# A change to a kernel

A Trainium2 kernel in raw Bass. Each change is traced through the code before it is run; then its result is given, and at the end why.

## The inputs

From the reference program:

~~~python
kernel_name = 'mk_hybrid_d1_jaxref_r8_850f54'
~~~

The reference program's inputs, by name, type and shape:

~~~text
L0_attn_a_x: float32 [2, 1024, 128]
L0_attn_a_norm_w: float32 [128]
L0_attn_a_in_w: float32 [512, 128]
L0_attn_a_in_b: float32 [512]
L0_attn_a_dwa_k: float32 [256, 1, 4]
L0_attn_a_dwa_b: float32 [256]
L0_attn_a_A: float32 [256, 16]
L0_attn_a_Bm: float32 [16, 256]
L0_attn_a_sym_k: float32 [256, 1, 9]
L0_attn_a_sym_b: float32 [256]
L0_attn_a_pw_w: float32 [256, 256]
L0_attn_a_pw_b: float32 [256]
L0_attn_a_ha_w: float32 [128, 256]
L0_attn_a_ha_b: float32 [128]
L0_attn_a_hb_w: float32 [128, 256]
L0_attn_a_hb_b: float32 [128]
L0_attn_a_fuse_w: float32 [256, 256]
L0_attn_a_fuse_b: float32 [256]
L0_attn_a_out_w: float32 [128, 256]
L0_attn_a_out_b: float32 [128]
L0_attn_b_qkv_w: float32 [384, 128]
L0_attn_b_qkv_b: float32 [384]
L0_attn_b_out_w: float32 [128, 128]
L0_attn_b_out_b: float32 [128]
L0_ffn_fast_b: float32 [16, 16]
L0_ffn_w_fc: float32 [512, 128]
L0_ffn_w_proj: float32 [128, 512]
L0_ffn_u: float32 [512, 16]
L0_ffn_v: float32 [16, 128]
L0_ffn_gate: float32 []
~~~

## The kernel

This version passes the check below. Parts that the changes do not touch are left out, as marked.

~~~python
from contextlib import ExitStack
import concourse.bass as bass
from concourse import mybir
F32 = mybir.dt.float32
BF16 = mybir.dt.bfloat16
ALU = mybir.AluOpType
ACT = mybir.ActivationFunctionType
AX = mybir.AxisListType
P = 128
B, L, D = 2, 1024, 128
NT = B * L // P
BT = L // P
CH = 512
NCH = B * L // CH
TC = CH // P
DI = 2 * D
KC = DI // P
DS = 16
DC = 4
KS = 9
PAD = 4
LP = L + 2 * PAD
HID = 512
KH = HID // P
RANK = 16
H, HD = 16, 8
QH = 4
GQ = H // QH
NQ = B * GQ
PARTS = 3
QK_ROWS = PARTS * PARTS * HD
SHIFT_ROW = QK_ROWS
ROWS = 96
NBUF = 3
VW = 32
EPS_LN, EPS_RMS = 1e-5, 1e-6
SCALE = float(HD) ** -0.5
STEPS = 2 * BT
NR = 3
NPB = 4
ORDER = "emememevm"
EBANKS = (0, 1, 3)
E_MORE = 24
MBANKS = (4, 5, 6, 7)
COPY_O_AFTER = 0
MS = ORDER.count("m")
HT = QH * TC
NU = 2 * HT
LEAD = 16
MQ = 2 * (NU + 2)
M0 = NU + LEAD
ROW_MAX_AT = 1
TURN_MAX_AT = 3
TURN_O_AT = 2
O_NUMBER = (TURN_O_AT * MS, (BT + TURN_O_AT) * MS + 2)
O_NUMBER_LAST = (TURN_O_AT * MS, NU - LEAD + 2)
O_LAST = M0 + (NQ - 1) * MQ + NU - LEAD + 3
STORED = 16 * 2 * PARTS
NEGATED = [NU + TURN_MAX_AT]
for n in range(NQ):
    for half in range(2):
        units = (half + 1) * NU - LEAD + TURN_MAX_AT * (n < NQ - 1)
        outputs = sum(units > at * MS for at in (TURN_O_AT, BT + TURN_O_AT))
        NEGATED.append(M0 + n * MQ + units + outputs + half)
PROJECT_AT = (11, 12)
SHIFT = 16 * PARTS
assert MQ % len(MBANKS) == 0 and M0 % len(MBANKS) == 0 and MS * BT == NU and LEAD % MS == 0
assert STEPS % NPB == 0 and QH * STEPS % len(EBANKS) == 1
IN_B, SYM_B, DWA_B, PW_B, HA_B, HB_B, FU_B, NORM, BQ, BK = 0, 4, 6, 8, 10, 11, 12, 14, 15, 16
NVEC = 17
TURN_MIX, TURN_F1, TURN_QKV, TURN_F2 = (NCH * i for i in range(4))
TOK_MIX, TOK_F1, TOK_V, TOK_AO, TOK_F2 = [0, 1, 2, 3], [4, 5, 7, 9], [6, 8, 10, 11], [12, 13, 14, 15], [16, 17, 18, 19]
VAR0 = (0, 1, 1 + NCH, 1 + 2 * NCH)
WIDE_IN = 0
IN_ORDER = [(0, 2), (0, 3), (1, 2), (1, 3), (0, 0), (0, 1), (1, 0), (1, 1)]
WIDE_Y = WIDE_IN + 4 * NCH
WIDE_F1 = WIDE_Y + KC * NCH
WIDE_QK = WIDE_F1 + KH * NCH
WIDE_F2 = WIDE_QK + 2 * NCH
def exp_bank(n0, e, last):
    if not last or e < E_MORE:
        return EBANKS[(n0 + e) % 3], 3
    ring = [EBANKS[(n0 + E_MORE + i) % 3] for i in range(3)] + [4, 5]
    return ring[(e - E_MORE) % 5], 3 if e < E_MORE + 5 else 5
def build(nc, ins, out):
    x_d, norm_w, in_w, in_b, dwa_k, dwa_b, A_d, Bm_d, sym_k, sym_b, pw_w, pw_b, ha_w, ha_b, hb_w, hb_b, \
        fuse_w, fuse_b, out_w, out_b, qkv_w, qkv_b, ao_w, ao_b, fb_d, wfc_d, wproj_d, u_d, v_d, gate_d = ins
    ctx = ExitStack()
    with ctx:
        def sb(name, shape, dt=F32):
            return ctx.enter_context(nc.sbuf_tensor(name, shape, dt))
        def sem(name):
            return ctx.enter_context(nc.semaphore(name))
# ... lines 94 to 114 left out
        aob_bc = sb("aob_bc", [P, D])
        ident = sb("ident", [P, P])
        vcol = sb("vcol", [P, NVEC])
        in_T = sb("in_T", [P, 4, D])
# ... lines 119 to 156 left out
        v_tok = us[:, :, :].rearrange("p b l -> p (b l)")[:, 0:NT * H * HD].rearrange("p (i d) -> p i d", i=NT)
        qt = [sb(f"qt{r}", [ROWS, 2, QH, CH], BF16)[:, :, :, :] for r in range(NBUF - 1)]
        kt = [sb(f"kt{r}", [ROWS, 2, QH, CH], BF16)[:, :, :, :] for r in range(NBUF - 1)]
        for i, buf in enumerate((qt, kt)):
            buf.append(val_h[0:ROWS, i * QH * L:(i + 1) * QH * L].rearrange("p (h j t) -> p h j t", h=2, j=QH))
        v4 = [sb(f"v4_{r}", [P, BT, QH, VW]) for r in range(NBUF)]
        ones_rows = xr[:, :, :].rearrange("p i d -> p (i d)").bitcast(BF16)[0:PARTS, :]
        pexp = [gate[:, 0, :, :], gate[:, 1, :, :], acc[:, 0, :, :], acc[:, 1, :, :]]
        pexp = [b.rearrange("p k l -> p (k l)").rearrange("p (j c) -> p j c", j=QH) for b in pexp]
        o_sb = sb("o_sb", [P, CH])
        o_rc = sb("o_rc", [P, TC, QH])
        attn = sb("attn", [P, NQ, HD, QH * BT])
        relu = gate_f[:, 0:NR * CH].rearrange("p (i c) -> p i c", i=NR)
        qk_r = gate_f[:, NR * CH:(NR + 2) * CH].rearrange("p (w c) -> p w c", w=2)
        attn_f = attn[:, :, :, :].rearrange("p n d w -> p (n d w)")
        qk_s = [attn_f[:, 0:PARTS * CH], gate_f[:, (NR + 2) * CH:(NR + 2 + PARTS) * CH]]
        qk_s = [b.bitcast(BF16).rearrange("p (w i c) -> p w i c", w=2, i=PARTS) for b in qk_s]
        u_rows = h[:, :, :].rearrange("p i d -> p (i d)").rearrange("p (b l) -> p b l", b=B)
        tap_bufs = [attn_f[:, i * CH:(i + 1) * CH] for i in range(4)]
        mx = sb("mx", [P, 2, HT, 2])
        mx_row = sb("mx_row", [P, HT])
        nm = sb("nm", [HT, P])
        nr = sb("nr", [HT, P])
        nm_s = sb("nm_s", [HT, PARTS, P], BF16)
        ps = [ctx.enter_context(nc.psum_tensor(f"ps{i}", [P, CH], F32)) for i in range(8)]
        def bank(i):
            return ps[i][:, :]
        def tap_buf(j):
            return tap_bufs[(j - 1) % 4]
        q_scr = nc.dram_tensor("q_scr", [PARTS, GQ * HD, NCH, QH, CH], BF16, kind="Internal").ap()
        k_scr = nc.dram_tensor("k_scr", [PARTS, GQ * HD, NCH, QH, CH], BF16, kind="Internal").ap()
        s_x = [sem(f"s_x{c}") for c in range(NCH)]
        s_w_in, s_w_taps, s_w_mix, s_vec = sem("s_w_in"), sem("s_w_taps"), sem("s_w_mix"), sem("s_vec")
        s_w_tern, s_w_ffn, s_w_att = sem("s_w_tern"), sem("s_w_ffn"), sem("s_w_att")
        ident_zero, ident_ready, pads_ready = sem("ident_zero"), sem("ident_ready"), sem("pads_ready")
        consts_ready, v4_zero, v4_ones = sem("consts_ready"), sem("v4_zero"), sem("v4_ones")
        dve_step, rc_ready, shift_step, xr_step = sem("dve_step"), sem("rc_ready"), sem("shift_step"), sem("xr_step")
        setup_mm, setup_ev, tern_ready, ua_ready = sem("setup_mm"), sem("setup_ev"), sem("tern_ready"), sem("ua_ready")
        us_in = [sem(f"us_in{b}") for b in range(B)]
        var_ready, std_ready, xn_ready = sem("var_ready"), sem("std_ready"), sem("xn_ready")
        xr_coef, xr_ready = sem("xr_coef"), sem("xr_ready")
        turn_mm, turned = sem("turn_mm"), sem("turned")
        wide_mm, wide_read = sem("wide_mm"), sem("wide_read")
        tok_mm, tok_read = sem("tok_mm"), sem("tok_read")
        u_mm, u_read, conv_done, silu_done = sem("u_mm"), sem("u_read"), sem("conv_done"), sem("silu_done")
        tap_ready, tap_added = sem("tap_ready"), sem("tap_added")
        sq_ready = sem("sq_ready")
        part0_ready, part1_ready, split_ready = sem("part0_ready"), sem("part1_ready"), sem("split_ready")
        scr_done = [sem(f"scr_done{i}") for i in range(2)]
        qk_in = [sem(f"qk_in{r}") for r in range(NBUF)]
        shift_in, v4_ready = sem("shift_in"), sem("v4_ready")
        exp_mm, exp_done, pv_mm = sem("exp_mm"), sem("exp_done"), sem("pv_mm")
        o_copied = sem("o_copied")
        m_mm, m_read, rows_ready, max_step = sem("m_mm"), sem("m_read"), sem("rows_ready"), sem("max_step")
        shift_split = sem("shift_split")
        attn_flat = sem("attn_flat")
        ao_biased, stored = sem("ao_biased"), sem("stored")
        x_src = x_d.rearrange("b (i p) d -> p (b i) d", p=P)
        out_dst = out.rearrange("b (i p) d -> p (b i) d", p=P)
        vectors = [(at, v.rearrange("(m p) -> m p", p=P)) for at, v in (
            (IN_B, in_b), (SYM_B, sym_b), (DWA_B, dwa_b), (PW_B, pw_b), (HA_B, ha_b), (HB_B, hb_b), (FU_B, fuse_b),
            (NORM, norm_w))]
        q_k_biases = [(at, qkv_b.rearrange("(a h w d) -> w a h d", a=1, w=3, d=HD)[w]) for at, w in ((BQ, 0), (BK, 1))]
        block = ctx.enter_context(nc.Block())
        @block.sync
        def _(sp):
            for c in range(NCH):
                sp.dma_start(x[:, TC * c:TC * c + TC, :], x_src[:, TC * c:TC * c + TC, :]).then_inc(s_x[c], 16)
            for at, v in vectors[5:]:
                sp.dma_start(vec_n[at:at + v.shape[0], :], v).then_inc(s_vec, 16)
            for at, v in q_k_biases:
                sp.dma_start(vec_n[at:at + 1, :].rearrange("a (h d) -> a h d", d=HD), v).then_inc(s_vec, 16)
            for dst, src in ((ksym[:, :, :], sym_k.rearrange("(k p) o t -> p k (o t)", p=P)),
                             (a_n[:, :, :], A_d.rearrange("(k p) s -> p k s", p=P)),
# ... lines 231 to 243 left out
            for b in range(B):
                sp.wait_ge(u_read, 2 * (b + 1))
                for t in range(DC):
                    at = PAD + 1 - t
                    sp.dma_start(us[32 * t:32 * t + 32, b, at:at + L],
                                 u_rows[32 * t:32 * t + 32, b, :]).then_inc(us_in[b], 16)
            def store_parts(c):
                for w, scr in ((0, q_scr), (1, k_scr)):
                    sp.wait_ge(split_ready, 2 * c + w + 1)
                    for i in range(PARTS):
                        sp.dma_start(scr[i, :, c, :, :].rearrange("x j t -> j x t"),
                                     qk_s[c % 2][:, w, i, :]).then_inc(scr_done[c % 2], 16)
            def load_quad(n):
                b, g = divmod(n, GQ)
                rows = slice(g * HD, (g + 1) * HD)
                for i in range(PARTS):
                    at = i * PARTS * HD
                    src = q_scr[i, rows, 2 * b:2 * b + 2, :, :].rearrange("d h j t -> d (h j t)")
                    dst = qt[n % NBUF][at:at + PARTS * HD, :, :, :].rearrange("x h j t -> x (h j t)")
                    sp.dma_start(dst, src.unsqueeze(0).broadcast_to([PARTS, HD, QH * L])).then_inc(qk_in[n % NBUF], 16)
                    src = k_scr[:, rows, 2 * b:2 * b + 2, :, :].rearrange("i d h j t -> i d (h j t)")
                    dst = kt[n % NBUF][at:at + PARTS * HD, :, :, :].rearrange("x h j t -> x (h j t)")
                    sp.dma_start(dst, src).then_inc(qk_in[n % NBUF], 16)
            def load_shift(hn):
                sp.wait_ge(shift_split, hn + 1)
                n, half = divmod(hn, 2)
                for i in range(PARTS):
                    dst = qt[n % NBUF][SHIFT_ROW + i:SHIFT_ROW + i + 1, half, :, :]
                    sp.dma_start(dst.rearrange("a j (k p) -> a (j k) p", p=P),
                                 nm_s[:, i, :]).then_inc(shift_in, 16)
            sp.wait_ge(consts_ready, 2 * NBUF + 1)
            for r in range(NBUF):
                sp.dma_start(kt[r][SHIFT_ROW:SHIFT_ROW + PARTS, :, :, :].rearrange("i h j t -> i (h j t)"),
                             ones_rows).then_inc(qk_in[r], 16)
            store_parts(0)
# ... lines 279 to 287 left out
            for n in range(NQ):
                if 1 <= n and n + 2 < NQ:
                    sp.wait_ge(exp_mm, STEPS * QH * n)
                    if n + 2 == GQ:
                        for i in range(2):
# ... lines 293 to 297 left out
            for c in range(NCH):
                sp.wait_ge(tok_read, TOK_F2[c] + 1)
                sp.dma_start(out_dst[:, TC * c:TC * c + TC, :], x[:, TC * c:TC * c + TC, :]).then_inc(stored, 16)
            sp.wait_ge(stored, 16 * NCH)
        @block.gpsimd
        def _(pool):
            pool.memset(ident[:, :], 0.0).then_inc(ident_zero, 1)
            pool.wait_ge(ident_zero, 1)
            pool.affine_select(out=ident[:, :], in_=ident[:, :], compare_op=ALU.not_equal, fill=1.0, base=0,
# ... lines 307 to 339 left out
            for r in range(NBUF):
                pool.memset(qt[r][64:ROWS, :, :, :].bitcast(F32), 0.0).then_inc(consts_ready, 1)
                pool.memset(kt[r][64:ROWS, :, :, :].bitcast(F32), 0.0).then_inc(consts_ready, 1)
            pool.wait_ge(consts_ready, 2 * NBUF)
            pool.memset(ones_rows, 1.0).then_inc(consts_ready, 1)
# ... lines 345 to 348 left out
            for c in range(NCH):
                tiles = slice(TC * c, TC * (c + 1))
                pool.wait_ge(xn_ready, NCH * 2 + c + 1)
                pool.tensor_tensor(x[:, tiles, :], x[:, tiles, :],
                                   aob_bc[:, :].unsqueeze(1).broadcast_to([P, TC, D]), ALU.add).then_inc(ao_biased, 1)
                for w in range(2):
                    pool.wait_ge(part1_ready, 2 * c + w + 1)
# ... lines 356 to 359 left out
            def quad_v(n):
                b, g = divmod(n, GQ)
                if n >= NBUF:
                    pool.wait_ge(pv_mm, STEPS * (n - NBUF + 1))
                src = v_tok[:, b * BT:(b + 1) * BT, :].rearrange("p c (j g d) -> p g c j d", g=GQ, d=HD)
                pool.tensor_copy(v4[n % NBUF][:, :, :, 0:HD], src[:, g, :, :, :]).then_inc(v4_ready, 1)
            def split_shift(hn):
                pool.wait_ge(m_read, NEGATED[hn] + 1)
                if hn:
                    pool.wait_ge(shift_in, hn * SHIFT)
                pool.tensor_copy(nm_s[:, 0, :], nm[:, :]).then_inc(shift_step, 1)
                pool.wait_ge(shift_step, hn * 3 + 1)
                pool.tensor_tensor(nr[:, :], nm[:, :], nm_s[:, 0, :], ALU.subtract).then_inc(shift_step, 1)
                pool.wait_ge(shift_step, hn * 3 + 2)
                pool.tensor_copy(nm_s[:, 1, :], nr[:, :]).then_inc(shift_step, 1)
                pool.wait_ge(shift_step, hn * 3 + 3)
                pool.tensor_tensor(nm_s[:, 2, :], nr[:, :], nm_s[:, 1, :], ALU.subtract).then_inc(shift_split, 1)
            for n in range(NBUF):
# ... lines 378 to 386 left out
        def _(act):
            act.dma_start(in_n[:, :, :], in_w.rearrange("(m p) d -> p m d", p=P)).then_inc(s_w_in, 16)
            for at, v in vectors[:5]:
                act.dma_start(vec_n[at:at + v.shape[0], :], v).then_inc(s_vec, 16)
            def root(f, lo, hi, k=0):
                act.activation(small[:, f, k + 1, lo:hi], small[:, f, k, lo:hi], ACT.Sqrt).then_inc(std_ready, 1)
            def turn_copy(i):
                c = i % NCH
                act.wait_ge(turn_mm, i + 1)
                act.activation(hT[:, c * CH:(c + 1) * CH], bank(i % 2), ACT.Copy).then_inc(turned, 1)
            def ev(k, dst, src, func=ACT.Copy, **kw):
                act.wait_ge(setup_mm, k)
                act.activation(dst, src, func, **kw).then_inc(setup_ev, 1)
            def flat(w):
                return w[:, :, :].rearrange("p m o -> p (m o)")
# ... lines 402 to 419 left out
            def causal_out(b):
                for q in range(2):
                    act.wait_ge(u_mm, 2 * b + q + 1)
                    act.activation(u_rows[:, b, q * CH:(q + 1) * CH], bank(6 + q), ACT.Copy).then_inc(u_read, 1)
            def tap(j):
                k, src = KC - 1, val[:, B - 1, KC - 1, j + CH:j + L]
                if j == 0:
                    act.activation(acc[:, B - 1, k, CH:L], src, ACT.Identity, scale=ksym[:, k, 0:1],
                                   bias=vcol[:, SYM_B + k:SYM_B + k + 1]).then_inc(tap_ready, 1)
                else:
                    if j > 4:
                        act.wait_ge(tap_added, j - 4)
                    act.activation(tap_buf(j), src, ACT.Identity, scale=ksym[:, k, j:j + 1]).then_inc(tap_ready, 1)
            def silu(b):
                for k in range(KC):
                    if (b, k) == (B - 1, KC - 1):
                        act.wait_ge(tap_added, KS - 1)
                        act.wait_ge(conv_done, 2 * KC * B - 1)
                    else:
                        act.wait_ge(conv_done, 2 * (KC * b + k + 1))
                    act.activation(acc[:, b, k, :], acc[:, b, k, :], ACT.Silu).then_inc(silu_done, 1)
# ... lines 441 to 479 left out
            def stds(f, c):
                act.wait_ge(var_ready, VAR0[f] + c + 1)
                root(f, TC * c, TC * (c + 1))
            def first_parts(c):
                for w in range(2):
                    i = WIDE_QK + 2 * c + w
                    act.wait_ge(wide_mm, i + 1)
                    if c >= 2:
                        act.wait_ge(scr_done[c % 2], STORED * (c // 2))
                    act.activation(qk_s[c % 2][:, w, 0, :], bank(2 + i % 4), ACT.Identity,
                                   bias=vcol[:, BQ + w:BQ + w + 1]).then_inc(part0_ready, 1)
            def second_parts(c):
                for w in range(2):
                    act.wait_ge(wide_read, WIDE_QK + 2 * c + w + 1)
                    act.activation(qk_s[c % 2][:, w, 1, :], qk_r[:, w, :], ACT.Copy).then_inc(part1_ready, 1)
            def rectify(c, wide0, sq0):
                for m in range(KH):
                    i, n = wide0 + KH * c + m, KH * c + m
                    act.wait_ge(wide_mm, i + 1)
                    if sq0 + n >= NR:
                        act.wait_ge(sq_ready, sq0 + n - NR + 1)
                    act.activation(relu[:, n % NR, :], bank(2 + i % 4), ACT.Relu).then_inc(wide_read, 1)
# ... lines 502 to 528 left out
            second_parts(3)
            def copy_o(hn, turned_at):
                act.wait_ge(pv_mm, hn * BT + BT)
                if turned_at is not None:
                    act.wait_ge(m_mm, turned_at)
                act.activation(o_sb[:, :], bank(2), ACT.Copy).then_inc(o_copied, 1)
            def quad(n0, trip, first, last):
                n = trip * NBUF + n0
                for s in range(STEPS):
                    if not (first and s < NPB):
                        act.wait_ge(pv_mm, n * STEPS + (s - NPB + 1))
                    for j in range(QH):
                        act.wait_ge(exp_mm, n * (STEPS * QH) + (s * QH + j + 1))
                        act.activation(pexp[s % NPB][:, j, :], bank(exp_bank(n0, s * QH + j, last)[0]), ACT.Exp,
                                       scale=SCALE).then_inc(exp_done, 1)
                        if s == 1 and j == COPY_O_AFTER and not first:
                            copy_o(n * 2 - 1, n * MQ + (M0 - MQ + O_NUMBER[1] + 1))
                        if s == BT + 1 and j == COPY_O_AFTER:
                            copy_o(n * 2, None if first else n * MQ + (M0 + O_NUMBER[0] + 1))
# ... lines 548 to 564 left out
        def _(dve):
            steps = [0]
            def settled(ins):
                steps[0] += 1
                ins.then_inc(dve_step, 1)
                dve.wait_ge(dve_step, steps[0])
# ... lines 571 to 583 left out
            def chunk_stats(f, c):
                stats(f, TC * c, TC * (c + 1))
            def norm(f, c):
                lo, hi = TC * c, TC * (c + 1)
                dve.wait_ge(std_ready, VAR0[f] + c + 1)
                settled(dve.reciprocal(small[:, f, 2, lo:hi], small[:, f, 1, lo:hi]))
                settled(dve.scalar_tensor_tensor(out=small[:, f, 3, lo:hi], in0=mv[:, f, lo:hi, 0], scalar=-1.0,
                                                 in1=small[:, f, 2, lo:hi], op0=ALU.mult, op1=ALU.mult))
                for i in range(lo, hi):
                    ins = dve.tensor_scalar(h[:, i, :], x[:, i, :], small[:, f, 2, i:i + 1],
                                            small[:, f, 3, i:i + 1], ALU.mult, ALU.add)
                    if i == hi - 1:
                        ins.then_inc(xn_ready, 1)
# ... lines 597 to 613 left out
            for c in range(NCH):
# ... lines 615 to 618 left out
                if c == 1:
                    dve.tensor_scalar(xr_c[:, :], small[:, 0, 4, :], 1.0, None, ALU.add).then_inc(xr_coef, 1)
                    dve.scalar_tensor_tensor(out=small[:, 0, 6, :], in0=mv[:, 0, :, 0], scalar=-1.0,
                                             in1=small[:, 0, 4, :], op0=ALU.mult, op1=ALU.mult).then_inc(xr_coef, 1)
# ... lines 623 to 631 left out
            dve.tensor_reduce(sc[:, 0, 0:KH], wfc, AX.X, ALU.add,
                              apply_absolute_value=True).then_inc(dve_step, 1)
            steps[0] += 1
            settled(dve.tensor_reduce(sc[:, 0, KH:KH + 1], wpr_n[:, :], AX.X, ALU.add, apply_absolute_value=True))
            dve.tensor_scalar(sc[:, 1, 0:KH], sc[:, 0, 0:KH], 1.0 / D, 1e-5, ALU.mult, ALU.max).then_inc(dve_step, 1)
            steps[0] += 1
            settled(dve.tensor_scalar(sc[:, 1, KH:KH + 1], sc[:, 0, KH:KH + 1], 1.0 / HID, 1e-5, ALU.mult, ALU.max))
            dve.tensor_scalar(sc[:, 2, :], sc[:, 1, :], 0.5, None, ALU.mult).then_inc(dve_step, 1)
            dve.tensor_scalar(sc[:, 3, :], sc[:, 1, :], -0.5, None, ALU.mult).then_inc(dve_step, 1)
            steps[0] += 2
            dve.wait_ge(dve_step, steps[0])
# ... lines 643 to 655 left out
            def conv(b, streams):
                tap = {}
                for j in range(KS):
                    for k, lo, w in streams:
                        src, dst = val[:, b, k, j + lo:j + lo + w], acc[:, b, k, lo:lo + w]
                        if j == 0:
                            ins = dve.tensor_scalar(dst, src, ksym[:, k, 0:1], vcol[:, SYM_B + k:SYM_B + k + 1],
                                                    ALU.mult, ALU.add)
                        else:
                            dve.wait_ge(dve_step, tap[k, lo])
                            ins = dve.scalar_tensor_tensor(out=dst, in0=src, scalar=ksym[:, k, j:j + 1], in1=dst,
                                                           op0=ALU.mult, op1=ALU.add)
                        if j < KS - 1:
                            steps[0] += 1
                            tap[k, lo] = steps[0]
                            ins.then_inc(dve_step, 1)
                        else:
                            ins.then_inc(conv_done, 2 * w // L)
            def gated(b):
                for q in range(2):
                    for m in range(KC):
                        i = WIDE_Y + (2 * b + q) * KC + m
                        dve.wait_ge(wide_mm, i + 1)
                        dve.scalar_tensor_tensor(out=gate[:, b, m, q * CH:(q + 1) * CH], in0=bank(2 + i % 4),
                                                 scalar=cb[:, m:m + 1], in1=gate[:, b, m, q * CH:(q + 1) * CH],
                                                 op0=ALU.add, op1=ALU.mult).then_inc(wide_read, 1)
            def mixed(c):
                dve.wait_ge(tok_mm, TOK_MIX[c] + 1)
                dve.wait_ge(xr_ready, TC * (c + 1))
                add_tokens(TOK_MIX, c, xr)
            def add_tokens(tok, c, base):
                tiles = slice(TC * c, TC * (c + 1))
                dve.tensor_tensor(x[:, tiles, :].rearrange("p i d -> p (i d)"), bank(6 + tok[c] % 2),
                                  base[:, tiles, :].rearrange("p i d -> p (i d)"), ALU.add).then_inc(tok_read, 1)
            dve.wait_ge(setup_ev, 1)
            dve.wait_ge(wide_read, WIDE_IN + 4)
# ... lines 692 to 698 left out
            def squares(c, wide0, tok):
                for m in range(KH):
                    i = wide0 + KH * c + m
                    dve.wait_ge(wide_read, i + 1)
                    if c >= 2 and m == 0:
                        dve.wait_ge(tok_mm, tok[c - 2] + 1)
                    r = relu[:, (KH * c + m) % NR, :]
                    dve.tensor_tensor(r2_buf[:, c % 2, m, :], r, r, ALU.mult).then_inc(sq_ready, 1)
            def take_tokens(tok, c):
                dve.wait_ge(tok_mm, tok[c] + 1)
                add_tokens(tok, c, x)
            def qkv_out(c):
                tiles = slice(TC * c, TC * (c + 1))
                for w in range(2):
                    i = WIDE_QK + 2 * c + w
                    dve.wait_ge(part0_ready, 2 * c + w + 1)
                    if c:
                        dve.wait_ge(split_ready, 2 * (c - 1) + w + 1)
                    dve.scalar_tensor_tensor(out=qk_r[:, w, :], in0=bank(2 + i % 4),
                                             scalar=vcol[:, BQ + w:BQ + w + 1], in1=qk_s[c % 2][:, w, 0, :],
                                             op0=ALU.add, op1=ALU.subtract).then_inc(wide_read, 1)
                dve.wait_ge(tok_mm, TOK_V[c] + 1)
                dve.tensor_tensor(v_tok[:, tiles, :], bank(6 + TOK_V[c] % 2).rearrange("p (i d) -> p i d", d=D),
                                  bv_bc[:, :].unsqueeze(1).broadcast_to([P, TC, D]), ALU.add).then_inc(tok_read, 1)
            def mix_stats(c):
                dve.wait_ge(tok_read, TOK_MIX[c] + 1)
                chunk_stats(1, c)
# ... lines 726 to 735 left out
            squares(0, WIDE_F1, TOK_F1)
            norm(1, 3)
            for c in range(NCH):
                if c + 1 < NCH:
                    squares(c + 1, WIDE_F1, TOK_F1)
                if c >= 2:
                    qkv_out(c - 2)
                take_tokens(TOK_F1, c)
                dve.wait_ge(tok_read, TOK_F1[c] + 1)
                chunk_stats(2, c)
                norm(2, c)
            qkv_out(2)
            qkv_out(3)
            def unit_max(half, u, i, k):
                dve.wait_ge(m_mm, i + 1)
                dve.tensor_reduce(mx[:, half, u // 2, u % 2:u % 2 + 1], bank(MBANKS[k % 4]), AX.X,
                                  ALU.max).then_inc(m_read, 1)
            def row_max(half, i):
                dve.wait_ge(m_read, i)
                dve.tensor_tensor(mx_row[:, :], mx[:, half, :, 0], mx[:, half, :, 1], ALU.max).then_inc(rows_ready, 1)
            def negate(hn, i, k):
                dve.wait_ge(m_mm, i + 1)
                if not isinstance(hn, int) or hn >= 1:
                    dve.wait_ge(shift_split, hn)
                dve.tensor_scalar(nm[:, :], bank(MBANKS[k % 4])[0:HT, 0:P], -1.0, None,
                                  ALU.mult).then_inc(m_read, 1)
            def norm_o(n, half, i, k):
                dve.wait_ge(m_read, i)
                dve.wait_ge(m_mm, i + 1)
                o = bank(MBANKS[k % 4]).rearrange("p (c j w) -> p c j w", c=TC, j=QH)
                dve.reciprocal(o_rc[:, :, :], o[:, :, :, HD]).then_inc(rc_ready, 1)
                dve.wait_ge(rc_ready, n * 2 + (half + 1))
                quad_out = attn[:, n, :, :] if isinstance(n, int) else attn[:, bass.ds(n, 1), :, :].rearrange(
                    "p a d w -> p (a d) w")
                dst = quad_out.rearrange("p d (j c) -> p c j d", j=QH)[:, TC * half:TC * (half + 1), :, :]
                dve.tensor_tensor(dst, o[:, :, :, 0:HD], o_rc[:, :, :].unsqueeze(3).broadcast_to([P, TC, QH, HD]),
                                  ALU.mult).then_inc(m_read, 1)
            def maxima(hn, half, u, i, k, exist):
                if u == ROW_MAX_AT:
                    row_max(1 - half, i - u if exist else i)
                if u == TURN_MAX_AT:
                    negate(hn - 1, i, k)
                    i, k = i + 1, k + 1
                if exist:
                    unit_max(half, u, i, k)
                    k = k + 1
                return k
            def flatten(c, quads):
                b, q = divmod(c, 2)
                dst = h[:, TC * c:TC * (c + 1), :].rearrange("p d (j g w) -> p g d j w", j=QH, g=GQ)
                for g in quads:
                    src = attn[:, GQ * b + g, TC * q:TC * (q + 1), :].rearrange("p d (j w) -> p d j w", j=QH)
                    dve.tensor_copy(dst[:, g, :, :, :], src).then_inc(attn_flat, 1)
            def projected(c):
                dve.wait_ge(ao_biased, c + 1)
                take_tokens(TOK_AO, c)
                dve.wait_ge(tok_read, TOK_AO[c] + 1)
                chunk_stats(3, c)
            def quad(n, first, last):
                base = n * MQ + M0
                k = 1 if first else 0
                for s in range(STEPS):
                    half = s // BT
                    if s % BT == TURN_O_AT and not (first and half == 0):
                        norm_o(n if half else n - 1, 1 - half, base + k, k)
                        k += 1
                        if last and half:
                            projected(0)
                            projected(1)
                    if last and s == BT:
                        dve.wait_ge(m_read, base + k)
                        for c, quads in ((0, range(GQ)), (1, range(GQ)), (2, range(GQ - 1)), (3, range(GQ - 1))):
                            flatten(c, quads)
                    for m in range(MS):
                        h, u = divmod(NU + LEAD + s * MS + m, NU)
                        if not (last and h > 2):
                            k = maxima(n * 2 + h, h % 2, u, base + k, k, not (last and h == 2))
            for u in range(NU):
                unit_max(0, u, u, u)
            k = NU
            for u in range(LEAD):
                k = maxima(1, 1, u, k, k, True)
            quad(0, True, False)
            with dve.Fori(0, 2) as i:
                for q in range(NBUF):
                    quad(i * NBUF + (1 + q), False, False)
            quad(NQ - 1, False, True)
            norm_o(NQ - 1, 1, O_LAST, O_LAST)
            dve.wait_ge(m_read, O_LAST + 1)
            flatten(2, [GQ - 1])
            flatten(3, [GQ - 1])
# ... lines 827 to 838 left out
        def _(pe):
            pe.wait_ge(ident_ready, 1)
            pe.wait_ge(s_vec, 16 * 10)
            pe.transpose(bank(0)[:, 0:NVEC], vec_n[:, :], ident[0:NVEC, 0:NVEC]).then_inc(setup_mm, 1)
            pe.wait_ge(s_w_in, 16)
            for m in range(4):
                mm = pe.transpose(bank(1)[:, m * P:(m + 1) * P], in_n[:, m, :], ident[:, :])
            mm.then_inc(setup_mm, 1)
            def turn(i, src):
                if i >= 2:
                    pe.wait_ge(turned, i - 1)
                for t in range(TC):
                    mm = pe.transpose(bank(i % 2)[:, t * P:(t + 1) * P], src(t), ident[:, :])
                mm.then_inc(turn_mm, 1)
            def turn_h(f, i):
                c = i % NCH
                pe.wait_ge(xn_ready, f * NCH + c + 1)
                turn(i, lambda t: h[:, TC * c + t, :])
            def wide(i, pairs):
                if i >= 4:
                    pe.wait_ge(wide_read, i - 3)
                for k, (w, a) in enumerate(pairs):
                    mm = pe.matmul(bank(2 + i % 4), w, a, start=(k == 0), stop=(k == len(pairs) - 1))
                mm.then_inc(wide_mm, 1)
            def tokens(i, pairs):
                if i >= 2:
                    pe.wait_ge(tok_read, i - 1)
                for t in range(TC):
                    group = pairs(t)
                    for k, (a, w) in enumerate(group):
                        mm = pe.matmul(bank(6 + i % 2)[:, t * P:(t + 1) * P], a, w,
                                       start=(k == 0), stop=(k == len(group) - 1))
                mm.then_inc(tok_mm, 1)
            def causal(b):
                for q in range(2):
                    if b:
                        pe.wait_ge(u_read, 2 * (b - 1) + q + 1)
                    for k in range(KC):
                        mm = pe.matmul(bank(6 + q), ua[:, k, :], val[:, b, k, PAD + q * CH:PAD + (q + 1) * CH],
                                       start=(k == 0), stop=(k == KC - 1))
                    mm.then_inc(u_mm, 1)
            def y_mm(b, q, blocks=range(KC)):
                pe.wait_ge(us_in[b], 16 * DC)
                for m in blocks:
                    cols = slice(q * CH, (q + 1) * CH)
                    wide(WIDE_Y + (2 * b + q) * KC + m,
                         [(wb_T[:, k, m * P:(m + 1) * P], acc[:, b, k, cols]) for k in range(KC)]
                         + [(g_T[:, m * P:(m + 1) * P], us[:, b, PAD + q * CH:PAD + (q + 1) * CH])])
# ... lines 887 to 914 left out
            for w in range(3):
                pe.transpose(bank(5)[:, w * P:(w + 1) * P], qkv_n[:, w, :], ident[:, :])
            pe.transpose(bank(5)[:, 3 * P:4 * P], ao_n[:, :], ident[:, :]).then_inc(setup_mm, 1)
            causal(1)
            pe.wait_ge(u_read, 2 * B)
# ... lines 920 to 934 left out
            pe.wait_ge(setup_ev, 7)
            pe.matmul(bank(1)[0:RANK, :], fb_n[:, :], u_T[:, :], start=True, stop=True).then_inc(setup_mm, 1)
            for k in range(KC):
                mm = pe.matmul(bank(4)[0:DS, 0:1], a_n[:, k, :], vcol[:, DWA_B + k:DWA_B + k + 1],
# ... lines 939 to 941 left out
            for k in range(KC):
                mm = pe.matmul(bank(2)[:, k * DI:(k + 1) * DI], xy[:, k * P:(k + 1) * P], fu_T[:, 1, :],
                               start=True, stop=True)
            mm.then_inc(setup_mm, 1)
            pe.wait_ge(setup_ev, 12)
            pe.matmul(bank(3)[:, 0:DI], y1rep[:, :], fu_T[:, 0, :], start=True, stop=True).then_inc(setup_mm, 1)
            pe.wait_ge(setup_ev, 14)
            pe.wait_ge(silu_done, KC)
            y_mm(0, 0, [0])
            pe.matmul(bank(6), v_n[:, :], z_s[:, :], start=True, stop=False)
            for m in range(KH):
                mm = pe.matmul(bank(6)[:, m * P:(m + 1) * P], tern_fc[:, m, :], ident[:, :], start=False,
                               stop=(m == KH - 1))
            mm.then_inc(setup_mm, 1)
            y_mm(0, 0, [1])
            for k in range(KC):
                mm = pe.matmul(bank(0)[:, k:k + 1], bm_n[:, k * P:(k + 1) * P], v1[:, :], start=True, stop=True)
            mm.then_inc(setup_mm, 1)
            for k in range(KC):
# ... lines 961 to 971 left out
            for o in range(KC):
                pe.matmul(bank(0)[:, o:o + 1], fu_T[:, 0, o * P:(o + 1) * P], v3[:, :], start=True, stop=False)
                mm = pe.matmul(bank(0)[:, o:o + 1], fu_T[:, 1, o * P:(o + 1) * P], w1[:, :], start=False, stop=True)
            mm.then_inc(setup_mm, 1)
            pe.wait_ge(setup_ev, 20)
# ... lines 977 to 988 left out
            def fc(c, turn0, wide0):
                pe.wait_ge(turned, turn0 + c + 1)
                for m in range(KH):
                    wide(wide0 + KH * c + m, [(fc_T[:, m * P:(m + 1) * P], hT[:, c * CH:(c + 1) * CH])])
            def proj(c, sq0, tok):
                pe.wait_ge(sq_ready, sq0 + KH * (c + 1))
                tokens(tok[c], lambda t: [(r2_buf[:, c % 2, m, t * P:(t + 1) * P], wp_T[:, m, :])
                                            for m in range(KH)])
            def qk(c):
                pe.wait_ge(turned, TURN_QKV + c + 1)
                for w in range(2):
                    wide(WIDE_QK + 2 * c + w, [(att_T[:, w, :], hT[:, c * CH:(c + 1) * CH])])
            def v(c):
                tokens(TOK_V[c], lambda t: [(hT[:, c * CH + t * P:c * CH + (t + 1) * P], att_T[:, 2, :])])
# ... lines 1003 to 1010 left out
            fc(3, TURN_F1, WIDE_F1)
            qk(0)
            v(0)
            turn_h(2, TURN_QKV + 1)
            proj(2, 0, TOK_F1)
            qk(1)
            v(1)
            proj(3, 0, TOK_F1)
            turn_h(2, TURN_QKV + 2)
            qk(2)
            v(2)
            turn_h(2, TURN_QKV + 3)
            qk(3)
            v(3)
            def m_free(i):
                if not isinstance(i, int) or i >= len(MBANKS):
                    pe.wait_ge(m_read, i - (len(MBANKS) - 1))
            def max_mm(r, half, u, i, k):
                (j, c), keys = divmod(u // 2, TC), u % 2
                m_free(i)
                pe.matmul(bank(MBANKS[k % 4]), qt[r][0:QK_ROWS, half, j, c * P:(c + 1) * P],
                          kt[r][0:QK_ROWS, keys, j, :], start=True, stop=True).then_inc(m_mm, 1)
            def turn_max(hn, i, k):
                pe.wait_ge(rows_ready, hn + 1)
                m_free(i)
                pe.transpose(bank(MBANKS[k % 4])[0:HT, 0:P], mx_row[:, :], ident[:, :]).then_inc(m_mm, 1)
            def turn_o(hn, i, k):
                pe.wait_ge(o_copied, hn + 1)
                m_free(i)
                for t in range(TC):
                    mm = pe.transpose(bank(MBANKS[k % 4])[:, t * P:(t + 1) * P], o_sb[:, t * P:(t + 1) * P],
                                      ident[:, :])
                mm.then_inc(m_mm, 1)
            def pv(r, n, s):
                pe.wait_ge(exp_done, n * (STEPS * QH) + QH * (s + 1))
                if s == 0:
                    pe.wait_ge(v4_ready, n + 1)
                hn = n * 2 + s // BT
                if s % BT == 0 and not (isinstance(n, int) and hn == 0):
                    pe.wait_ge(o_copied, hn)
                for j in range(QH):
                    mm = pe.matmul(bank(2)[VW * j:VW * (j + 1), :], v4[r][:, s % BT, j, :], pexp[s % NPB][:, j, :],
                                   start=(s % BT == 0), stop=(s % BT == BT - 1), tile_position=(0, VW * j))
                mm.then_inc(pv_mm, 1)
            def loads(n0, trip):
                return (trip + n0 // NBUF + 1) * (16 * 2 * PARTS) + 16
            def project(c):
                pe.wait_ge(attn_flat, (GQ, 2 * GQ, 4 * GQ - 1, 4 * GQ)[c])
                tokens(TOK_AO[c], lambda t: [(h[:, TC * c + t, :], att_T[:, 3, :])])
            def quad(n0, trip, first, last):
                n = trip * NBUF + n0
                r, nxt, prev = n0 % NBUF, (n0 + 1) % NBUF, (n0 - 1) % NBUF
                base = n * MQ + M0
                k = 1 if first else 0
                for s in range(STEPS):
                    half, tile = divmod(s, BT)
                    j = 0
                    if tile == 0:
                        pe.wait_ge(shift_in, (n * 2 + half) * SHIFT + SHIFT)
                    if tile == TURN_O_AT and not (first and half == 0):
                        turn_o(n * 2 + half - 1, base + k, k)
                        k += 1
                    if last and s * QH == E_MORE:
                        pe.wait_ge(m_read, base + k)
                    if last and s in PROJECT_AT:
                        pe.wait_ge(m_read, base + k)
                        project(PROJECT_AT.index(s))
                    for at, kind in enumerate(ORDER):
                        if kind == "e":
                            e = s * QH + j
                            at_bank, behind = exp_bank(n0, e, last)
                            if not first or e >= behind:
                                pe.wait_ge(exp_done, n * (STEPS * QH) + (e - behind + 1))
                            keys = kt[r][:, tile // TC, j, tile % TC * P:(tile % TC + 1) * P]
                            pe.matmul(bank(at_bank), keys,
                                      qt[r][:, half, j, :], start=True, stop=True).then_inc(exp_mm, 1)
                            j += 1
                        elif kind == "v" and s:
                            pv(r, n, s - 1)
                        elif kind == "v" and not first:
                            pv(prev, n - 1, STEPS - 1)
                        elif kind == "m":
                            h, u = divmod(NU + LEAD + s * MS + ORDER[:at].count("m"), NU)
                            if u == TURN_MAX_AT and not (last and h > 2):
                                turn_max(n * 2 + h - 1, base + k, k)
                                k += 1
                            if last and h >= 2:
                                continue
                            if h == 2 and u == 0:
                                pe.wait_ge(qk_in[nxt], loads(n0 + 1, trip))
                            max_mm(nxt if h >= 2 else r, h % 2, u, base + k, k)
                            k += 1
            pe.wait_ge(turned, TURN_QKV + NCH)
            pe.wait_ge(wide_read, WIDE_QK + 2 * NCH)
            pe.wait_ge(tok_read, TOK_V[-1] + 1)
            pe.wait_ge(qk_in[0], loads(0, 0))
            k = 0
            for u in range(NU + LEAD):
                if u == NU + TURN_MAX_AT:
                    turn_max(0, k, k)
                    k += 1
                max_mm(0, u // NU, u % NU, k, k)
                k += 1
            quad(0, 0, True, False)
            with pe.Fori(0, 2) as i:
                for q in range(NBUF):
                    quad(1 + q, i, False, False)
            quad(NQ - 1, 0, False, True)
            pv((NQ - 1) % NBUF, NQ - 1, STEPS - 1)
            pe.wait_ge(tok_read, TOK_AO[1] + 1)
            turn_o(2 * NQ - 1, O_LAST, O_LAST)
            project(2)
            turn_h(3, TURN_F2)
            project(3)
            turn_h(3, TURN_F2 + 1)
            fc(0, TURN_F2, WIDE_F2)
            for c in range(NCH):
# ... lines 1128 to 1132 left out
_INS = ['L0_attn_a_x', 'L0_attn_a_norm_w', 'L0_attn_a_in_w', 'L0_attn_a_in_b', 'L0_attn_a_dwa_k', 'L0_attn_a_dwa_b',
# ... lines 1134 to 1138 left out
def kernel(**inputs):
# ... lines 1140 to 1144 left out
    for name in _INS:
# ... lines 1146 to 1149 left out
        args.append(nc.dram_tensor(f"in_{name}", a.shape, mybir.dt.from_np(a.dtype), kind="ExternalInput").ap())
    out = nc.dram_tensor("out", (B, L, D), F32, kind="ExternalOutput").ap()
    build(nc, args, out)
    r = run_bass_kernel_spmd(nc, [arrays], core_ids=[0])
    return r.results[0]["out"]
~~~

## The check

Each version is built for the chip and then run in the instruction-level simulator with its race detector on. The run must end, and the outputs must be finite and agree with the reference within bounds. A version can fail by a data race, a semaphore race, a deadlock, NaN or inf, wrong values, a read of memory that it has not written, or a refusal by the build. The simulator fills memory that was never written with NaN and refuses most reads of bytes that still belong to an earlier tile. The race detector takes semaphore waits and drains, with what follows from them, as order. Queue order serves between TensorE's matmuls and transposes, except in the row-tile case below; on another engine it does not order a compute instruction's write after an earlier compute instruction's read, whatever the distance. It also counts as data races, when nothing orders them, two engines on one PSUM bank and 32-partition quadrant, reads included; two matmuls from different row tiles of one tiling mode into one bank and quadrant; and two Pool instructions in which different Q7 cores both read or both write the same 16 partitions, the cores being counted from each operand's start partition. A wait on an engine's compute instruction covers its earlier compute instructions. Most reads of SBUF or PSUM bytes last written under another tensor's name are refused, padding included.

## Change 1, to the kernel above

~~~diff
--- before.py
+++ after.py
@@ -41,16 +41,15 @@
 ORDER = "emememevm"
 EBANKS = (0, 1, 3)
 E_MORE = 24
-MBANKS = (4, 5, 6, 7)
+MRING = 2
 COPY_O_AFTER = 0
-MS = ORDER.count("m")
+MS = ORDER.count("m") // 2
 HT = QH * TC
-NU = 2 * HT
-LEAD = 16
+NU = HT
+LEAD = 8
 MQ = 2 * (NU + 2)
 M0 = NU + LEAD
-ROW_MAX_AT = 1
-TURN_MAX_AT = 3
+TURN_MAX_AT = 2
 TURN_O_AT = 2
 O_NUMBER = (TURN_O_AT * MS, (BT + TURN_O_AT) * MS + 2)
 O_NUMBER_LAST = (TURN_O_AT * MS, NU - LEAD + 2)
@@ -64,7 +63,7 @@
         NEGATED.append(M0 + n * MQ + units + outputs + half)
 PROJECT_AT = (11, 12)
 SHIFT = 16 * PARTS
-assert MQ % len(MBANKS) == 0 and M0 % len(MBANKS) == 0 and MS * BT == NU and LEAD % MS == 0
+assert MQ % MRING == 0 and M0 % MRING == 0 and MS * BT == NU and LEAD % MS == 0
 assert STEPS % NPB == 0 and QH * STEPS % len(EBANKS) == 1
 IN_B, SYM_B, DWA_B, PW_B, HA_B, HB_B, FU_B, NORM, BQ, BK = 0, 4, 6, 8, 10, 11, 12, 14, 15, 16
 NVEC = 17
@@ -173,14 +172,16 @@
         qk_s = [b.bitcast(BF16).rearrange("p (w i c) -> p w i c", w=2, i=PARTS) for b in qk_s]
         u_rows = h[:, :, :].rearrange("p i d -> p (i d)").rearrange("p (b l) -> p b l", b=B)
         tap_bufs = [attn_f[:, i * CH:(i + 1) * CH] for i in range(4)]
-        mx = sb("mx", [P, 2, HT, 2])
-        mx_row = sb("mx_row", [P, HT])
+        mx = sb("mx", [P, 2, HT])
         nm = sb("nm", [HT, P])
         nr = sb("nr", [HT, P])
         nm_s = sb("nm_s", [HT, PARTS, P], BF16)
-        ps = [ctx.enter_context(nc.psum_tensor(f"ps{i}", [P, CH], F32)) for i in range(8)]
+        ps = [ctx.enter_context(nc.psum_tensor(f"ps{i}", [P, CH], F32)) for i in range(4)]
+        pm = [ctx.enter_context(nc.psum_tensor(f"pm{i}", [P, 2 * CH], F32)) for i in range(MRING)]
         def bank(i):
-            return ps[i][:, :]
+            return ps[i][:, :] if i < 4 else pm[(i - 4) // 2][:, (i % 2) * CH:(i % 2 + 1) * CH]
+        def m_bank(k, keys=0):
+            return pm[k % MRING][:, keys * CH:(keys + 1) * CH]
         def tap_buf(j):
             return tap_bufs[(j - 1) % 4]
         q_scr = nc.dram_tensor("q_scr", [PARTS, GQ * HD, NCH, QH, CH], BF16, kind="Internal").ap()
@@ -207,7 +208,7 @@
         shift_in, v4_ready = sem("shift_in"), sem("v4_ready")
         exp_mm, exp_done, pv_mm = sem("exp_mm"), sem("exp_done"), sem("pv_mm")
         o_copied = sem("o_copied")
-        m_mm, m_read, rows_ready, max_step = sem("m_mm"), sem("m_read"), sem("rows_ready"), sem("max_step")
+        m_mm, m_read = sem("m_mm"), sem("m_read")
         shift_split = sem("shift_split")
         attn_flat = sem("attn_flat")
         ao_biased, stored = sem("ao_biased"), sem("stored")
@@ -748,21 +749,17 @@
             qkv_out(3)
             def unit_max(half, u, i, k):
                 dve.wait_ge(m_mm, i + 1)
-                dve.tensor_reduce(mx[:, half, u // 2, u % 2:u % 2 + 1], bank(MBANKS[k % 4]), AX.X,
-                                  ALU.max).then_inc(m_read, 1)
-            def row_max(half, i):
-                dve.wait_ge(m_read, i)
-                dve.tensor_tensor(mx_row[:, :], mx[:, half, :, 0], mx[:, half, :, 1], ALU.max).then_inc(rows_ready, 1)
+                dve.tensor_reduce(mx[:, half, u:u + 1], pm[k % MRING][:, :], AX.X, ALU.max).then_inc(m_read, 1)
             def negate(hn, i, k):
                 dve.wait_ge(m_mm, i + 1)
                 if not isinstance(hn, int) or hn >= 1:
                     dve.wait_ge(shift_split, hn)
-                dve.tensor_scalar(nm[:, :], bank(MBANKS[k % 4])[0:HT, 0:P], -1.0, None,
+                dve.tensor_scalar(nm[:, :], m_bank(k)[0:HT, 0:P], -1.0, None,
                                   ALU.mult).then_inc(m_read, 1)
             def norm_o(n, half, i, k):
                 dve.wait_ge(m_read, i)
                 dve.wait_ge(m_mm, i + 1)
-                o = bank(MBANKS[k % 4]).rearrange("p (c j w) -> p c j w", c=TC, j=QH)
+                o = m_bank(k).rearrange("p (c j w) -> p c j w", c=TC, j=QH)
                 dve.reciprocal(o_rc[:, :, :], o[:, :, :, HD]).then_inc(rc_ready, 1)
                 dve.wait_ge(rc_ready, n * 2 + (half + 1))
                 quad_out = attn[:, n, :, :] if isinstance(n, int) else attn[:, bass.ds(n, 1), :, :].rearrange(
@@ -771,8 +768,6 @@
                 dve.tensor_tensor(dst, o[:, :, :, 0:HD], o_rc[:, :, :].unsqueeze(3).broadcast_to([P, TC, QH, HD]),
                                   ALU.mult).then_inc(m_read, 1)
             def maxima(hn, half, u, i, k, exist):
-                if u == ROW_MAX_AT:
-                    row_max(1 - half, i - u if exist else i)
                 if u == TURN_MAX_AT:
                     negate(hn - 1, i, k)
                     i, k = i + 1, k + 1
@@ -797,7 +792,7 @@
                 for s in range(STEPS):
                     half = s // BT
                     if s % BT == TURN_O_AT and not (first and half == 0):
-                        norm_o(n if half else n - 1, 1 - half, base + k, k)
+                        norm_o(n if half else n - 1, 1 - half, base + k, 1 if last and half else k)
                         k += 1
                         if last and half:
                             projected(0)
@@ -1023,22 +1018,25 @@
             qk(3)
             v(3)
             def m_free(i):
-                if not isinstance(i, int) or i >= len(MBANKS):
-                    pe.wait_ge(m_read, i - (len(MBANKS) - 1))
-            def max_mm(r, half, u, i, k):
-                (j, c), keys = divmod(u // 2, TC), u % 2
+                if not isinstance(i, int) or i >= MRING:
+                    pe.wait_ge(m_read, i - (MRING - 1))
+            def max_mm(r, half, u, keys, i, k):
+                j, c = divmod(u, TC)
+                if keys == 0:
+                    m_free(i)
+                mm = pe.matmul(m_bank(k, keys), qt[r][0:QK_ROWS, half, j, c * P:(c + 1) * P],
+                               kt[r][0:QK_ROWS, keys, j, :], start=True, stop=True)
+                if keys:
+                    mm.then_inc(m_mm, 1)
+            def turn_max(half, behind, i, k):
+                pe.wait_ge(m_read, i - behind)
                 m_free(i)
-                pe.matmul(bank(MBANKS[k % 4]), qt[r][0:QK_ROWS, half, j, c * P:(c + 1) * P],
-                          kt[r][0:QK_ROWS, keys, j, :], start=True, stop=True).then_inc(m_mm, 1)
-            def turn_max(hn, i, k):
-                pe.wait_ge(rows_ready, hn + 1)
-                m_free(i)
-                pe.transpose(bank(MBANKS[k % 4])[0:HT, 0:P], mx_row[:, :], ident[:, :]).then_inc(m_mm, 1)
+                pe.transpose(m_bank(k)[0:HT, 0:P], mx[:, half, :], ident[:, :]).then_inc(m_mm, 1)
             def turn_o(hn, i, k):
                 pe.wait_ge(o_copied, hn + 1)
                 m_free(i)
                 for t in range(TC):
-                    mm = pe.transpose(bank(MBANKS[k % 4])[:, t * P:(t + 1) * P], o_sb[:, t * P:(t + 1) * P],
+                    mm = pe.transpose(m_bank(k)[:, t * P:(t + 1) * P], o_sb[:, t * P:(t + 1) * P],
                                       ident[:, :])
                 mm.then_inc(m_mm, 1)
             def pv(r, n, s):
@@ -1068,7 +1066,9 @@
                     if tile == 0:
                         pe.wait_ge(shift_in, (n * 2 + half) * SHIFT + SHIFT)
                     if tile == TURN_O_AT and not (first and half == 0):
-                        turn_o(n * 2 + half - 1, base + k, k)
+                        if last and half:
+                            pe.wait_ge(m_read, base + k)
+                        turn_o(n * 2 + half - 1, base + k, 1 if last and half else k)
                         k += 1
                     if last and s * QH == E_MORE:
                         pe.wait_ge(m_read, base + k)
@@ -1090,16 +1090,17 @@
                         elif kind == "v" and not first:
                             pv(prev, n - 1, STEPS - 1)
                         elif kind == "m":
-                            h, u = divmod(NU + LEAD + s * MS + ORDER[:at].count("m"), NU)
-                            if u == TURN_MAX_AT and not (last and h > 2):
-                                turn_max(n * 2 + h - 1, base + k, k)
+                            pair, keys = divmod(ORDER[:at].count("m"), 2)
+                            h, u = divmod(NU + LEAD + s * MS + pair, NU)
+                            if u == TURN_MAX_AT and not keys and not (last and h > 2):
+                                turn_max((h - 1) % 2, 0 if last and h == 2 else u, base + k, k)
                                 k += 1
                             if last and h >= 2:
                                 continue
-                            if h == 2 and u == 0:
+                            if h == 2 and u == 0 and not keys:
                                 pe.wait_ge(qk_in[nxt], loads(n0 + 1, trip))
-                            max_mm(nxt if h >= 2 else r, h % 2, u, base + k, k)
-                            k += 1
+                            max_mm(nxt if h >= 2 else r, h % 2, u, keys, base + k, k)
+                            k += keys
             pe.wait_ge(turned, TURN_QKV + NCH)
             pe.wait_ge(wide_read, WIDE_QK + 2 * NCH)
             pe.wait_ge(tok_read, TOK_V[-1] + 1)
@@ -1107,9 +1108,10 @@
             k = 0
             for u in range(NU + LEAD):
                 if u == NU + TURN_MAX_AT:
-                    turn_max(0, k, k)
+                    turn_max(0, TURN_MAX_AT, k, k)
                     k += 1
-                max_mm(0, u // NU, u % NU, k, k)
+                for keys in range(2):
+                    max_mm(0, u // NU, u % NU, keys, k, k)
                 k += 1
             quad(0, 0, True, False)
             with pe.Fori(0, 2) as i:
~~~

### Trace

1. The hunks in order.
- Constants: MBANKS goes, MRING = 2. MS 4→2, NU 32→16, LEAD 16→8, TURN_MAX_AT 3→2, ROW_MAX_AT removed; derived numbers follow.
- Assert: uses MRING.
- Buffers: `mx` becomes [P, 2, HT], `mx_row` goes. PSUM becomes four `ps` of 2 KiB and two `pm` of 4 KiB. `bank(4..7)` become slices of `pm`; `m_bank` is new.
- Semaphores: `rows_ready`, `max_step` go.
- DVE: `unit_max` reduces 1024 columns, `row_max` goes, `negate`/`norm_o` use `m_bank`.
- DVE `maxima`/`quad`: `row_max` call gone; the last `norm_o` uses slot 1.
- PE helpers: paired `max_mm`; `turn_max` reads `mx`.
- PE `quad` and lead-in: new waits, slot 1, pair counting.

2. Constants. HT = 16, MQ = 2*(16+2) = 36, M0 = 24, O_NUMBER = (4, 22), O_NUMBER_LAST = (4, 10), O_LAST = 24+252+8+3 = 287. Asserts: 36 and 24 are even, 2*8 = 16, 8 % 2 = 0. All hold.

3. PSUM space and names: 4*2 + 2*4 = 16 KiB per partition, exactly full. `bank(6)` is `pm[1][:, 0:512]`, `bank(7)` the other half. Setup writes and later reads of banks 4 to 7 pass through the same `pm` names, so no cross-name read arises. Each matmul or transpose output stays inside one 512-column half.

4. Is a DVE reduction over `pm[k % MRING][:, :]` legal? It is one PSUM input of 1024 fp32 crossing two banks; the Trainium skill's advanced-details page says trn2 can read several PSUM banks with one instruction. The output is `mx[:, half, u:u+1]`, [128, 1] in SBUF. Legal.

5. Numbering, lead-in. PE: units 0..15, then u=16, 17 take k=16, 17; at u=18 `turn_max(0, 2, 18, 18)`, then unit k=19, ending k=25. DVE: 16 units, then `maxima` u=0, 1 take 16, 17, `negate(0, 18, 18)`, unit 19, ending 25. NEGATED[0] = 18. `quad(0)` starts at base 24, k=1, matching.

6. Numbering, a middle quad (k=0). Steps 0 and 1: units 0..3. Step 2: `turn_o` at 4, units 5, 6. Step 3: 7, 8. Step 4 (h=2, u=0, 1): 9, 10. Step 5, u=2: turn at 11, units 12, 13. Steps 6 to 9 reach 21; step 10 `turn_o` at 22, units 23, 24; step 11: 25, 26; step 12 (h=3): 27, 28; step 13: turn at 29. The total is 32 + 2 + 2 = 36 = MQ. NEGATED: half 0 has units 10, outputs 1, giving 11; half 1 has 26+2+1 = 29. Both agree, and O_NUMBER's 4 and 22 are the `turn_o` events. The first quad starts at 1 and lacks the first `turn_o`, so its turn is again 11.

7. Last quad, n=7, base 276. Units 0..3, `turn_o` 4, units 5..8; from step 4 `continue`. Step 5: `turn_max` at k=9, matching NEGATED (units 8, outputs 1, sum 9). Step 10: `turn_o` at k=10, matching O_NUMBER_LAST[1]. k=11, so the next event is 287 = O_LAST. DVE's `maxima(..., exist False)` counts only the negate at 9, then `norm_o` at 10. Agreement holds.

8. Pairing. In "emememevm" the counts before each m are 0, 1, 2, 3, so (pair, keys) is (0,0), (0,1), (1,0), (1,1). Each pair closes inside a step, and `turn_o` sits at the step start, so nothing enters between the halves of a pair. `turn_max` needs u=2, which is pair 0 because 24+2s is even. `k += keys` counts once per pair. `qk_in` is awaited at keys 0 only, before both reads of `kt[nxt]`.

9. Could PE overwrite a slot still being reduced? Event i reuses the slot of i-2; `m_free` waits m_read >= i-1, which covers event i-2. At keys 1 no wait is made, but the one `m_read` increment of i-2 followed the reduction over both banks. `m_mm` is raised by the keys-1 matmul only; MATMULs complete in program order per the Trainium skill's TensorE page, so keys 0 is covered. Closed.

10. Does `turn_max` see all 16 columns of `mx`? At i=base+11 it waits m_read >= i-2, meaning events up to i-3 = 8, the last unit of the old half. In the lead-in it waits 16, covering units 0..15. In the last quad `behind` is 0: it waits 285, covering event 284 = base+8. The half index `(h-1) % 2` is 1 for h=2 and 0 for h=3; the lead-in uses 0. Closed, and `m_free` is stronger still.

11. With `mx_row` gone, PE reads `mx` directly: can DVE overwrite a column too early? Columns of half 1 are rewritten at h=3, event 27, whose `unit_max` waits m_mm >= base+28, after turn 11 on PE. Half 0 is turned at 29 and rewritten in the next quad from event 9. Meanwhile units at u=0, 1 write the other half. Closed by `dve.wait_ge(m_mm, i + 1)`.

12. Removed `row_max` waits: were other orders resting on them? `nm` rewriting waits `shift_split >= hn`; Pool had waited m_read of the previous negate. `o_rc` reuse rests on `norm_o`'s own `dve.wait_ge(m_read, i)`. Neither used `rows_ready`.

13. Last-quad bank sharing. At step 6 `pe.wait_ge(m_read, base + k)` is 286, so both slots are read before exp takes banks 4 and 5 (`pm[0]`). k=10 would be slot 0, hence slot 1 on both PE and DVE. Slot 1 last held event 9; PE waits 286, covering it. Project at step 11 waits 287, so `norm_o` has left bank 6 before TOK_AO[0] = 12 writes bank 6; 13 goes to bank 7.

14. Final `turn_o`: slot 287 % 2 = 1, bank 6, which the previous turn and project(0) also used. `m_free` asks only 286, but the step-11 wait for 287 precedes it, and `tok_read >= 14` covers DVE's reads of banks 6 and 7. Next project(2), token 14, writes bank 6 again: it waits attn_flat >= 15, which arises only in `flatten(2, [GQ - 1])` after `dve.wait_ge(m_read, O_LAST + 1)`. Closed.

15. o_sb: `copy_o(2n-1)` waits the m_mm of event 22 in quad n-1, plus one; `copy_o(2n)` that of event 4 in quad n. Those are the previous readers. The last copy lies in left-out ACT lines, and the printed O_NUMBER_LAST agrees with the event.

16. Deadlock? `negate(2n+1)` at event 11 needs split_shift(2n), whose own negate was event 29 of quad n-1. PE at step 8 awaits shift_in for 2n+1; event 11 was issued at step 5 and DVE needs nothing later from PE. At the next quad's start the shift rests on event 29, issued at step 13. PE may run two pairs ahead, still a step's worth. Parts of the Sync and Pool loops are left out; the printed waits show no cycle.

17. Values: u = j*TC + c as u//2 was, so `load_shift` rows match; the maximum over both key halves equals the old two-stage maximum. Entry to banks 4 to 7 still follows `wide_read` and `tok_read >= 12`.

18. No fault was found. The riskiest access is the last `turn_o` in bank 6 beside the projections, closed by the wait for 287, by `tok_read >= 14` and by `attn_flat >= 15`. The forecast is a pass, with slight doubt over unseen queue lines.

Verdict before the run: it passes the check (chance of passing: 92 in 100).

### Result

The version passed the check.

## Why change 1 passed

A near version failed with a data race:

~~~text
PsumBankConflict: PSUM bank conflict (core 0): PE WRITE(pm0) and the earlier Activation READ(pm0) both use PSUM bank 4, partitions 0-31, and nothing orders them: the earlier instruction is Activation instruction #616 and engine PE is only synchronized with Activation instructions through #615.
Prior Instruction I-2022 : ACT Activation wait:S[exp_mm]>=486 out=[dt.float32@gate_set+2560:[[4096, 128], [1, 512]]] in=[dt.float32@pm0_set:[[1024, 128], [1, 512]], 0, 0.3535533905932738, 0] func=ActivationFunctionType.Exp  update:S[exp_done]++1
[cut]
~~~

From that version to this one:

~~~diff
--- before.py
+++ after.py
@@ -793,5 +793,5 @@
                     half = s // BT
                     if s % BT == TURN_O_AT and not (first and half == 0):
-                        norm_o(n if half else n - 1, 1 - half, base + k, k)
+                        norm_o(n if half else n - 1, 1 - half, base + k, 1 if last and half else k)
                         k += 1
                         if last and half:
@@ -1067,5 +1067,7 @@
                         pe.wait_ge(shift_in, (n * 2 + half) * SHIFT + SHIFT)
                     if tile == TURN_O_AT and not (first and half == 0):
-                        turn_o(n * 2 + half - 1, base + k, k)
+                        if last and half:
+                            pe.wait_ge(m_read, base + k)
+                        turn_o(n * 2 + half - 1, base + k, 1 if last and half else k)
                         k += 1
                     if last and s * QH == E_MORE:
~~~

The easiest place to break was the last quad's second `turn_o`, at step 10. Its event is `base + k` = 276 + 10 = 286. With two slots, `k` = 10 selects `pm[0]`, whose first half is bank 4. From exp 24 on, `exp_bank` also hands out banks 4 and 5 in the last quad.

The near version did exactly that. Its message names the Activation read waiting `exp_mm` >= 486: 486 - 448 = 38, so it is exp 37, and (37 - 24) % 5 = 3 gives bank 4. PE had waited `o_copied` for the copy that follows exp 36, which fits "only synchronized ... through #615"; exp 37 is #616. `m_free` counts only `m_read`, and so orders nothing against ACT's exps.

The line that keeps this version right is `turn_o(n * 2 + half - 1, base + k, 1 if last and half else k)`, matched by the same slot in `norm_o`. Slot 1 is banks 6 and 7, which no exp uses. Its previous holder is event 285, so `m_read` >= 286 is needed. The added wait states it; the step 6 wait already gave the same 286, so the slot choice decides.

In the kernel before the change `k` was 18 there, and 18 % 4 = 2 chose bank 6. The rule, two engines on one bank and quadrant unordered, is in the message and in the Trainium skill's PSUM page.

On a chip. No chip run of this version is shown, and a pass in the simulator leaves that open.

The trace in hindsight. The forecast was right. Step 13 decided it: `k` = 10 would be slot 0, the `pm[0]` of the exps, and slot 1 is covered by 286.
Two phrases are false. Step 10, "`m_free` is stronger still": in the last quad `m_free` waits 284, while `behind` = 0 makes `turn_max` wait 285, which is what covers unit 284. Step 9, "Event i reuses the slot of i-2": events 286 and 287 each reuse the slot of i-1, which steps 13 and 14 then treat properly. Step 8's "nothing enters between the halves of a pair" holds for ring events only: by `ORDER` an exp matmul, and in the second pair `pv` too, stands between them, in other banks.
Step 16, and step 15 for the last copy, lean on left-out lines; the pass settles both for the simulator.

To carry over. When a PSUM ring shrinks and a late phase lends one of its slots to another consumer, recompute which slot each remaining ring event takes, and check that its wait counts that consumer's reads as well as the ring's own.
